# A change to a kernel

A Trainium2 kernel in raw Bass for eight cores. Each change is traced through the code before it is run; then its result is given, and at the end why.

## The inputs

From the reference program:

~~~python
kernel_name = 'mk_seq_postln_d1_jaxref_r8_8a362b'
~~~

The reference program's inputs, by name, type and shape, before any split over the cores:

~~~text
L0_attn_x: float32 [16, 512, 128]
L0_attn_Wq: float32 [128, 128]
L0_attn_bq: float32 [128]
L0_attn_Wk: float32 [128, 128]
L0_attn_bk: float32 [128]
L0_attn_Wv: float32 [128, 128]
L0_attn_bv: float32 [128]
L0_attn_Wo: float32 [128, 128]
L0_attn_bo: float32 [128]
L0_attn_Wks: float32 [128]
L0_attn_bks: float32 []
L0_ffn_gate_w: float32 [8, 128]
L0_ffn_w1: float32 [8, 128, 128]
L0_ffn_w2: float32 [8, 128, 128]
L0_ffn_w3: float32 [8, 128, 128]
L0_ffn_w1s: float32 [1, 128, 128]
L0_ffn_w2s: float32 [1, 128, 128]
L0_ffn_w3s: float32 [1, 128, 128]
~~~

## The kernel

This version passes the check below. Parts that the changes do not touch are left out, as marked.

~~~python
from contextlib import ExitStack
import numpy as np
import concourse.bass as bass
from concourse import mybir
ALU = mybir.AluOpType
ACT = mybir.ActivationFunctionType
F32 = mybir.dt.float32
BF16 = mybir.dt.bfloat16
F32R = mybir.dt.float32r
AX_X = mybir.AxisListType.X
CORES = 8
P = 128
BATCH, T, C = 16, 512, 128
SEQS = BATCH // CORES
HEADS = 16
HS = C // HEADS
KEEP = 64
QB = 64
NBLK = T // QB
NCAND = NBLK - 1
TURNS = SEQS * NBLK
EXPERTS = 8
# ... lines 23 to 28 left out
SCALE = 1.0 / HS ** 0.5
EPS = 1e-5
MASKED = -1e30
KVS = 2 * C + 1
HALVES = 2
SLOTS = HEADS // HALVES
PAIRS = SLOTS // 2
GRP = 4
VW = C + 2 * HS
VRING = 3
KRING = 3
# ... lines 40 to 46 stand in the diff
    r = np.arange(P)[:, None]
    c = np.arange(P)[None, :]
    u = r % QB
    t = {
        "ident": (r == c),
        "before": (r < c),
# ... lines 53 to 58 stand in the diff
        "odd": (r // HS % 2 == np.arange(2)[None, :]),
        "head": (r // HS % SLOTS == np.arange(SLOTS)[None, :]),
    }
    return np.concatenate([np.asarray(t[n], np.float32).reshape(P, w) for n, w in CONST_PARTS], axis=1)
def post_ln_layer(nc, x, x_t, wq_t, bq, w_kvs, b_kvs, wo_t, bo, gate_t, w1, w3, w2, consts, out):
    gate_dram = nc.dram_tensor("gate_dram", (UNITS, EXPERTS, UTOK), F32, kind="Internal").ap()
    with ExitStack() as ctx:
        def sb(name, shape, dt=F32):
            return ctx.enter_context(nc.sbuf_tensor(name, shape, dt))
        def bank(name):
            return ctx.enter_context(nc.psum_tensor(name, [P, 512], F32))
        def sem(name):
            return ctx.enter_context(nc.semaphore(name))
        table = sb("table", [P, sum(w for _, w in CONST_PARTS)])
        at, tables = 0, {}
        for n, w in CONST_PARTS:
            tables[n] = table[:, at:at + w]
            at += w
        ident = tables["ident"]
        ident_bf = sb("ident_bf", [P, P], BF16)
# ... lines 79 to 84 stand in the diff
        wkvs_sb = sb("wkvs_sb", [P, KVS])
        bias_all = sb("bias_all", [P, KVS])
        bias_new = sb("bias_new", [P, KVS])
        wo2 = sb("wo2", [P, 2, C])
        bo_sb = sb("bo_sb", [P, C])
        gate_w = sb("gate_w", [P, EXPERTS])
        w_hi = sb("w_hi", [P, 2, NE, HIDDEN], F32R)
        w_lo = sb("w_lo", [P, 2, NE, HIDDEN], F32R)
# ... lines 93 to 110 stand in the diff
        perm = sb("perm", [P, KEEP])
# ... lines 112 to 118 stand in the diff
        z1 = sb("z1", [P, UNITS, UT, C])
        stats = sb("stats", [P, 2, UT, 6])
        mv = sb("mv", [P, 2, UT, 2])
# ... lines 122 to 126 left out
        x1 = sb("x1", [P, UNITS, UT, C])
# ... lines 128 to 139 left out
        gate_b = [sb("gate_b", [P, EXPERTS, UTOK]),
                  qbd_bf[:].rearrange("p s k j q -> p (s k j q)").bitcast(F32).rearrange("p (e t) -> p e t", e=EXPERTS)]
        n_in = 2 * NE * HIDDEN
        arrivals = gate_b[0][:].rearrange("p e t -> p (e t)")
# ... lines 144 to 150 stand in the diff
        y_sb = xn_sb[:].rearrange("p s t c -> p (s t) c").rearrange("p (u j) c -> p u j c", j=UT)
        bank_a = [bank("bank_a0"), bank("bank_a1")]
        bank_b = [bank("bank_b0"), bank("bank_b1")]
# ... lines 154 to 160 stand in the diff
        gate_out = sem("gate_out")
        gate_in = [sem("gate_in0"), sem("gate_in1")]
        y_out = sem("y_out")
        q_done, kv_done, tp_done, count_done = sem("q_done"), sem("kv_done"), sem("tp_done"), sem("count_done")
        a_done, b_done, o_done, y_done = sem("a_done"), sem("b_done"), sem("o_done"), sem("y_done")
        x1t_done, logit_done, gatet_done = sem("x1t_done"), sem("logit_done"), sem("gatet_done")
# ... lines 167 to 173 stand in the diff
        tables_ready, ones_zeroed = sem("tables_ready"), sem("ones_zeroed")
        qbf_ready, qhi_ready, q_lo_done = sem("qbf_ready"), sem("qhi_ready"), sem("q_lo_done")
        kvs_ready, ties_done, beats_ready = sem("kvs_ready"), sem("ties_done"), sem("beats_ready")
        perm_ready, mask_ready, max_ready = sem("perm_ready"), sem("mask_ready"), sem("max_ready")
        rden_done, attn_ready, z1_ready = sem("rden_done"), sem("attn_ready"), sem("z1_ready")
        stats_done, mv_ready, x1_ready = sem("stats_done"), sem("mv_ready"), sem("x1_ready")
# ... lines 180 to 199 stand in the diff
                eng.wait_ge(s, count)
        def turn_of(i):
            return i % SEQS, i // SEQS
        def cand_of(k):
# ... lines 204 to 211 stand in the diff
            half = TILES // UNITS
            return t // half, half * s + t % half
        def mask_of(s, k):
            return mask0[:] if k == 0 else mask[:, s, k - 1, :]
        def banks_of(n):
            return bank_a if n % 2 == 0 else bank_b
# ... lines 218 to 220 left out
        @block.sync
        def _(sp):
            sp.dma_start(xt_sb[:, 0, :], x_t[0]).then_inc(xt_in[0], 16)
# ... lines 224 to 233 stand in the diff
                sp.wait_ge(gate_out, 16 * u + 16)
                if u == 0:
                    sp.wait_ge(w_lo_ready, len(W_PIECES))
                    sp.wait_ge(wo2_ready, 1)
                else:
                    sp.wait_ge(a_done, HALVES * TURNS)
                for part, e in enumerate((slice(0, GATES_FIRST), slice(GATES_FIRST, EXPERTS))):
                    sp.dma_start(gate_b[u][:, e, :].rearrange("p e t -> p (e t)"),
# ... lines 242 to 244 left out
            for u in range(UNITS):
                sp.wait_ge(y_ready, u + 1)
                for s in range(SEQS):
                    sp.dma_start(out[s].rearrange("(t p) c -> p t c", p=P)[:, half * u:half * (u + 1), :],
                                 y_sb[:, u, half * s:half * (s + 1), :]).then_inc(y_out, 16)
            sp.wait_ge(y_out, 16 * UNITS * SEQS)
        @block.gpsimd
# ... lines 252 to 273 stand in the diff
                pool.tensor_copy(
                    vals[:, s, c % VRING].rearrange("p (r w) -> p r w", w=VW)[:, :, 0:C].rearrange(
                        "p r (g m) -> p r g m", g=GRP)[:, :, :, 0:2 * HS],
                    kvs[:, s, c % 2, C:2 * C].rearrange("p (g r i) -> p r g i", g=GRP, r=2)).then_inc(vals_ready, 1)
            def weigh(i):
                pool.wait_ge(exp_done, HALVES * i + 2)
                e = probs[0:QB, i % 2]
                pool.tensor_tensor(e, e, tables["times"][0:QB, :].unsqueeze(1).to_broadcast([QB, HEADS, QB]),
                                   ALU.mult).then_inc(weighted, 1)
            def inverse_deviation(u, sets, moments_ready, added, ready):
                pool.wait_ge(moments_ready, u + 1)
                pool.tensor_tensor(var[:, sets], mv[:, sets, :, 1], eps[:], ALU.add).then_inc(added, 1)
                pool.wait_ge(added, u + 1)
                pool.tensor_tensor(rstd[:, sets], var[:, sets], minus_half[:], ALU.pow).then_inc(ready, 1)
            def scale_x(n):
# ... lines 289 to 293 left out
                wait(pool, x_lo_ready[n % 2], n // 2)
                pool.tensor_tensor(x_of(n), x1t[:, u, :], gate_b[u][:, ORDER[e], :], ALU.mult).then_inc(xe_ready, 1)
            def lower_x(n):
# ... lines 297 to 322 stand in the diff
                if 0 <= i - W_LO_AT < len(W_PIECES):
                    w, of = W_PIECES[i - W_LO_AT]
                    pool.wait_ge(w_hi_ready, i - W_LO_AT + 1)
                    pool.tensor_tensor(w_lo[:, w, of, :], w_in[:, w, of, :], w_hi[:, w, of, :], ALU.subtract).then_inc(w_lo_ready, 1)
# ... lines 327 to 338 left out
        def _(pe):
            def mm(out_, lhs, rhs, start=True, stop=True):
                return pe.matmul(out_, lhs, rhs, start=start, stop=stop, skip_group_check=True)
            m_read = [q_lo_done, 0]
            def use_bank_m(reader, count_after):
                wait(pe, *m_read)
                m_read[:] = reader, count_after
            def queries(s):
                pe.wait_ge(xt_in[s], 16)
                use_bank_m(q_lo_done, s + 1)
                mm(bank_m[:], wq_sb[:], xt_sb[:, s, :]).then_inc(q_done, 1)
            def project(s, c):
                if c == 1:
                    pe.wait_ge(xt_in[s], 16)
                    mm(bank_kv[s][:, 0:KVS], xt_sb[:, s, 0:P], wkvs_sb[:]).then_inc(kv_done, 1)
                    return
                pe.wait_ge(mask_ready, nth(s, c - 1))
                mm(bank_kv[s][KEEP:P, 0:KVS], xt_sb[:, s, QB * c:QB * (c + 1)], wkvs_sb[:])
                pe.wait_ge(perm_ready, nth(s, c - 1))
                mm(bank_kv[s][0:KEEP, 0:KVS], perm[:], kvs[:, s, (c - 1) % 2, :]).then_inc(kv_done, 1)
# ... lines 359 to 365 stand in the diff
                mm(bank_kv[s][:, 3 * P:4 * P], seen_bf[:], beats[:], stop=False)
                mm(bank_kv[s][:, 3 * P:4 * P], ident_bf[:], future_bf[:], start=False).then_inc(count_done, 1)
# ... lines 368 to 402 stand in the diff
                s, k = turn_of(i)
                c = cand_of(k)
                wait(pe, attn_ready, i)
                pe.wait_ge(vals_ready, nth(s, c))
                pe.wait_ge(exp_done, HALVES * i + 2)
                if k == 0:
                    pe.wait_ge(weighted, s + 1)
                for col in range(2):
                    for r in range(2):
                        for g in range(GRP):
                            rows = slice(32 * g, 32 * g + 32)
                            lhs = ones_pair[:, r, :] if col else vals[:, s, c % VRING, C * r + 32 * g:C * r + 32 * g + 32]
                            h = 4 * g + 2 * r
                            last = mm(bank_o[rows, P * col:P * (col + 1)], lhs,
                                      probs[:, i % 2, h:h + 2, :].rearrange("p h q -> p (h q)"),
                                      start=col == 0 and r == 0, stop=r == 1)
                last.then_inc(o_done, 1)
            def project_out(s, t):
                n = nth_tile(s, t)
                pe.wait_ge(attn_ready, SEQS * (2 * t + 1) + s + 1)
# ... lines 423 to 425 left out
                for h in range(2):
                    last = mm(bank_m[:, 0:C], attn[:, s, h].rearrange("p k q -> p (k q)"), wo2[:, h, :],
                              start=h == 0, stop=h == 1)
                last.then_inc(y_done, 1)
            def turn_x1(u):
                pe.wait_ge(x1_ready, u + 1)
                use_bank_m(x1t_ready, u + 1)
                for t in range(UT):
                    last = pe.transpose(bank_m[:, t * P:(t + 1) * P], x1[:, u, t, :], ident)
                last.then_inc(x1t_done, 1)
            def gate_logits(u):
                use_bank_m(lsub_ready, u + 1)
                for t in range(UT):
                    last = mm(bank_m[:, EXPERTS * t:EXPERTS * (t + 1)], x1t[:, u, t * P:(t + 1) * P], gate_w[:])
                last.then_inc(logit_done, 1)
            def turn_gates(u):
                pe.wait_ge(gate_ready, u + 1)
                use_bank_m(gate_rows_ready, u + 1)
                for t in range(UT):
                    last = pe.transpose(bank_m[0:EXPERTS, t * P:(t + 1) * P], gate[:, t, :], ident)
                last.then_inc(gatet_done, 1)
            def up(n):
                e = ORDER[n % NE]
                if n == 0:
                    pe.wait_ge(max_ready, HALVES * TURNS)
                    pe.wait_ge(w_lo_ready, len(W_PIECES))
                elif n == 1:
                    pe.wait_ge(exp_done, HALVES * TURNS)
# ... lines 454 to 456 left out
                hi, lo = x_hi[:, n % 2, :], x_lo[:, n % 2, :]
                for w, (bank_, done) in enumerate(zip(banks_of(n), (g_done, u_done))):
                    mm(bank_[:], w_hi[:, w, e, :], hi, stop=False)
                    mm(bank_[:], w_hi[:, w, e, :], lo, start=False, stop=False)
                    mm(bank_[:], w_lo[:, w, e, :], hi, start=False).then_inc(done, 1)
            def down(n):
                u, e = n // NE, n % NE
# ... lines 464 to 470 stand in the diff
                if e == NE - 1:
                    last.then_inc(ffn_done, 1)
            pe.wait_ge(wq_in, 16 * N_WQ)
            queries(0)
            pe.wait_ge(wkvs_in, 16)
            for s in range(SEQS):
                project(s, 1)
            pe.wait_ge(table_in, 16)
            turn(0, 1)
            pe.wait_ge(tables_ready, 1)
            for i in range(TURNS + 2):
                s, k = turn_of(i)
                s1, k1 = turn_of(i - 1)
                if 1 <= i and k1 + 2 <= NCAND:
                    turn(s1, k1 + 2)
                if i < TURNS:
                    logits_a(i)
                if i == 0:
                    queries(1)
                if i == 14:
                    turn_gates(0)
                if i < TURNS and k < NCAND:
                    count(s, k + 1)
                if 1 <= i <= TURNS:
# ... lines 495 to 504 stand in the diff
                    turn_x1(0)
                if i == 13:
                    gate_logits(0)
# ... lines 508 to 521 left out
                    turn_gates(1)
        @block.scalar
        def _(act):
# ... lines 525 to 559 stand in the diff
                               bank_b[g][:], ACT.Exp, scale=SCALE).then_inc(exp_done, 1)
            def copy_x1t(u):
                act.wait_ge(x1t_done, u + 1)
                act.wait_ge(kv_done, nth(SEQS - 1, NCAND))
                act.activation(x1t[:, u], bank_m[:], ACT.Copy).then_inc(x1t_ready, 1)
# ... lines 565 to 567 left out
            def copy_gates(u):
                act.wait_ge(gatet_done, u + 1)
                wait(act, gate_out, 16 * u)
# ... lines 571 to 577 stand in the diff
                else:
                    act.wait_ge(x1t_ready, n // NE + 1)
                act.activation(x_hi[:, n % 2, :], x_of(n), ACT.Copy).then_inc(x_hi_ready, 1)
            def tanh(n):
                act.wait_ge(g_done, n + 1)
                if n < 2:
# ... lines 584 to 605 stand in the diff
                    w, of = W_PIECES[i - W_HI_AT]
                    act.wait_ge(weights_in, 16 * N_WEIGHTS)
                    act.activation(w_hi[:, w, of, :], w_in[:, w, of, :], ACT.Copy).then_inc(w_hi_ready, 1)
# ... lines 609 to 623 left out
                    copy_gates(1)
        @block.vector
# ... lines 626 to 631 stand in the diff
            dve.wait_ge(table_in, 16)
            dve.tensor_copy(ident_bf[:], ident)
# ... lines 634 to 655 stand in the diff
                own = kvs[:, s, c % 2, 2 * C:KVS]
# ... lines 657 to 686 stand in the diff
                dve.reciprocal(rden[:].rearrange("p h q -> p (h q)"), bank_o[:, P:2 * P]).then_inc(rden_done, 1)
                dve.wait_ge(rden_done, i + 1)
                if k >= 2 and k % 2 == 0:
                    dve.wait_ge(y_done, nth_tile(s, k // 2 - 1))
                dve.tensor_tensor(attn[:, s, :, k % 2, :], bank_o[:, 0:P].rearrange("p (h q) -> p h q", h=2), rden[:],
                                  ALU.mult).then_inc(attn_ready, 1)
            def residual(s, t):
# ... lines 694 to 698 left out
                dve.tensor_tensor(z1[:, u, j, :], bank_m[:, 0:C], xn_sb[:, s, t, :], ALU.add).then_inc(z1_ready, 1)
            def moments(u, sets, z, summed, ready):
# ... lines 701 to 703 left out
                for t in range(UT):
                    last = dve.bn_aggr(mv[:, sets, t, :], stats[:, sets, t, :])
                last.then_inc(ready, 1)
# ... lines 707 to 709 left out
            def norm1(u):
                dve.wait_ge(rstd_ready, u + 1)
                for t in range(UT):
                    last = dve.tensor_scalar(x1[:, u, t, :], z1[:, u, t, :], mv[:, 0, t, 0:1], rstd[:, 0, t:t + 1],
                                             ALU.subtract, ALU.mult)
                last.then_inc(x1_ready, 1)
            def norm2_moments(u):
                dve.wait_ge(ffn_done, u + 1)
                dve.tensor_tensor(z2[:, u], bank_kv[u][:].rearrange("p (t c) -> p t c", c=C), x1[:, u], ALU.add).then_inc(z2_ready, 1)
                dve.wait_ge(z2_ready, u + 1)
                moments(u, 1, z2[:, u], stats2_done, mv2_ready)
            def norm2(u):
                dve.wait_ge(rstd2_ready, u + 1)
                for t in range(UT):
                    last = dve.tensor_scalar(y_sb[:, u, t, :], z2[:, u, t, :], mv[:, 1, t, 0:1], rstd[:, 1, t:t + 1],
                                             ALU.subtract, ALU.mult)
                last.then_inc(y_ready, 1)
# ... lines 727 to 729 left out
            def gates_shift(u):
                logits = bank_m[:, 0:UT * EXPERTS].rearrange("p (t e) -> p t e", e=EXPERTS)
                dve.wait_ge(logit_done, u + 1)
                dve.tensor_reduce(lmax[:], logits, AX_X, ALU.max).then_inc(gate_step, 1)
                dve.wait_ge(gate_step, GATE_STEPS * u + 1)
                dve.tensor_tensor(lsub[:], logits, lmax[:].unsqueeze(2).to_broadcast(over_e),
                                  ALU.subtract).then_inc(lsub_ready, 1)
# ... lines 737 to 741 left out
            def gates_softmax(u):
# ... lines 743 to 745 left out
                gate_chain(u, dve.tensor_tensor(score[:], lexp[:], linv[:].unsqueeze(2).to_broadcast(over_e), ALU.mult), 4)
                other, own = pairs_of_scores()
                gate_chain(u, dve.tensor_tensor(equal[:], other, own, ALU.is_equal), 5)
                ee = equal[:].rearrange("p t e f -> p t (e f)")
                gate_chain(u, dve.tensor_tensor(ee, ee, tables["lower8"].unsqueeze(1).to_broadcast(
                    [P, UT, EXPERTS ** 2]), ALU.mult), 6)
            def gates_choose(u):
                other, own = pairs_of_scores()
                gate_chain(u, dve.tensor_tensor(better[:], other, own, ALU.is_gt), 7)
                gate_chain(u, dve.tensor_tensor(better[:], better[:], equal[:], ALU.add), 8)
                gate_chain(u, dve.tensor_reduce(rank8[:], better[:], AX_X, ALU.add), 9)
# ... lines 757 to 764 stand in the diff
                gated = tanh_g[:, n % 2]
                bank_of_g, bank_of_u = banks_of(n)
                dve.scalar_tensor_tensor(gated, gated, 1.0, bank_of_g[:], ALU.add, ALU.mult).then_inc(gated_done, 1)
                dve.wait_ge(u_done, n + 1)
                dve.wait_ge(gated_done, n + 1)
                dve.scalar_tensor_tensor(hid[:, n % 2, :], gated, 0.5, bank_of_u[:], ALU.mult, ALU.mult).then_inc(hid_ready, 1)
# ... lines 771 to 808 stand in the diff
                    last.then_inc(wo2_ready, 1)
                if i == 11:
# ... lines 811 to 819 left out
            normalise(TURNS - 1)
# ... lines 821 to 863 left out
    for core in range(CORES):
# ... lines 865 to 872 left out
~~~

## The check

Each version is built for the chip and then run in the instruction-level simulator with its race detector on. The run must end, and the outputs must be finite and agree with the reference within bounds. A version can fail by a data race, a semaphore race, a deadlock, NaN or inf, wrong values, a read of memory that it has not written, or a refusal by the build. The simulator fills memory that was never written with NaN and refuses most reads of bytes that still belong to an earlier tile.

## Change 1, to the kernel above

~~~diff
--- before.py
+++ after.py
@@ -40,7 +40,8 @@
 SHARED = EXPERTS
 ORDER = [SHARED] + list(range(EXPERTS))
 N_UP = UNITS * NE
-CONST_PARTS = [("ident", P), ("before", P), ("seen", P), ("future", P), ("future0", P),
+BIG = -MASKED
+CONST_PARTS = [("ident", P), ("before", P), ("seen", P), ("future", P), ("future0", P), ("minus_same", P),
                ("slot", KEEP), ("times", QB), ("lower8", EXPERTS * EXPERTS), ("head", SLOTS),
                ("odd", 2)]
 def shape_constants():
@@ -53,6 +54,7 @@
         "seen": (r < KEEP) | (r - KEEP <= c % QB),
         "future": KEEP * (c - KEEP > u),
         "future0": (c > u),
+        "minus_same": -1 * (u == c % QB),
         "slot": np.broadcast_to(P - 1 - np.arange(KEEP), (P, KEEP)),
         "times": np.where(np.arange(QB)[None, :] == r, KEEP - np.arange(QB)[None, :], 1),
         "lower8": np.broadcast_to(np.tril(np.ones((EXPERTS, EXPERTS)), -1).reshape(1, -1), (P, EXPERTS ** 2)),
@@ -79,6 +81,8 @@
         negid_bf = sb("negid_bf", [P, P], BF16)
         seen_bf = sb("seen_bf", [P, P], BF16)
         future_bf = sb("future_bf", [P, P], BF16)
+        minus_same_bf = sb("minus_same_bf", [P, P], BF16)
+        too_many = sb("too_many", [P, 1])
         ones_pair = sb("ones_pair", [P, 2, 32])
         wq_sb = sb("wq_sb", [P, C])
         bq_sb = sb("bq_sb", [P, 1])
@@ -93,18 +97,15 @@
         w2_sb = sb("w2_sb", [P, NE, C])
         xt_sb = sb("xt_sb", [P, SEQS, T])
         xn_sb = sb("xn_sb", [P, SEQS, TILES, C])
-        q_hi = sb("q_hi", [P, SEQS, T], F32R)
-        q_lo = sb("q_lo", [P, SEQS, T], F32R)
+        q_hl = sb("q_hl", [P, SEQS, NBLK, 2, QB], F32R)
         q_bf = sb("q_bf", [P, SEQS, T], BF16)
-        qbd_hi = sb("qbd_hi", [P, SEQS, NBLK, SLOTS, QB], F32R)
-        qbd_lo = sb("qbd_lo", [P, SEQS, NBLK, SLOTS, QB], F32R)
+        qbd_hl = sb("qbd_hl", [P, SEQS, NBLK, 2, SLOTS, QB], F32R)
         qbd_bf = sb("qbd_bf", [P, SEQS, NBLK, SLOTS, QB], BF16)
         kvs = sb("kvs", [P, SEQS, 2, KVS])
         vals = sb("vals", [P, SEQS, VRING, 2 * VW])
-        kt = sb("kt", [P, HALVES, P])
-        kt_hi = sb("kt_hi", [P, SEQS, KRING, HALVES, P], F32R)
-        kt_lo = sb("kt_lo", [P, SEQS, KRING, HALVES, P], F32R)
-        kt_bf = sb("kt_bf", [P, SEQS, KRING, HALVES, P], BF16)
+        kt_hi = sb("kt_hi", [P, SEQS, KRING, P], F32R)
+        kt_lo = sb("kt_lo", [P, SEQS, KRING, P], F32R)
+        kt_bf = sb("kt_bf", [P, SEQS, KRING, P], BF16)
         ties = sb("ties", [P, P])
         beats = sb("beats", [P, P], BF16)
         wins = sb("wins", [P, 1])
@@ -112,7 +113,7 @@
         mask0 = sb("mask0", [P, P], BF16)
         mask = sb("mask", [P, SEQS, NCAND, P], BF16)
         rowmax = sb("rowmax", [P, 2, HALVES, PAIRS])
-        maxmask = sb("maxmask", [P, HALVES, PAIRS, P], BF16)
+        maxmask = sb("maxmask", [P, 2, HALVES, PAIRS, P], BF16)
         probs = sb("probs", [P, 2, HEADS, QB])
         rden = sb("rden", [P, 2, QB])
         attn = sb("attn", [P, SEQS, 2, 2, QB])
@@ -144,7 +145,8 @@
         w_in = arrivals[:, 0:n_in].rearrange("p (w e h) -> p w e h", w=2, e=NE)
         wo_in = arrivals[:, n_in:n_in + C]
         xe = sb("xe", [P, 2, UTOK])
-        x_hi, x_lo = q_hi, q_lo
+        halves_of_x = q_hl[:].rearrange("p s k v q -> p s (k v q)").rearrange("p s (w t) -> p s w t", w=2)
+        x_hi, x_lo = halves_of_x[:, :, 0, :], halves_of_x[:, :, 1, :]
         tanh_g = probs[:, 0].rearrange("p h q -> p (h q)").rearrange("p (b t) -> p b t", t=UTOK)
         hid = probs[:, 1].rearrange("p h q -> p (h q)").rearrange("p (b t) -> p b t", t=UTOK)
         z2 = z1
@@ -154,7 +156,8 @@
         bank_kv = [bank("bank_kv0"), bank("bank_kv1")]
         bank_o = bank("bank_o")
         bank_m = bank("bank_m")
-        wq_in, wkvs_in, bias_in = sem("wq_in"), sem("wkvs_in"), sem("bias_in")
+        wq_in, wkvs_in, bias_in, late_bias_in = sem("wq_in"), sem("wkvs_in"), sem("bias_in"), sem("late_bias_in")
+        spread_bf_in, spread_hl_in = [sem("spread_bf_in0"), sem("spread_bf_in1")], [sem("spread_hl_in0"), sem("spread_hl_in1")]
         table_in, weights_in = sem("table_in"), sem("weights_in")
         xt_in = [sem(f"xt_in{s}") for s in range(SEQS)]
         xn_in = sem("xn_in")
@@ -167,7 +170,7 @@
         g_done, u_done, ffn_done = sem("g_done"), sem("u_done"), sem("ffn_done")
         q_ready, kt_ready, exp_done = sem("q_ready"), sem("kt_ready"), sem("exp_done")
         qlo_ready, maxmask_ready = sem("qlo_ready"), sem("maxmask_ready")
-        dve_maxmask_ready = sem("dve_maxmask_ready")
+        qbd_zeroed = sem("qbd_zeroed")
         x1t_ready, lexp_ready, gate_rows_ready = sem("x1t_ready"), sem("lexp_ready"), sem("gate_rows_ready")
         tanh_done, x_hi_ready, w_hi_ready = sem("tanh_done"), sem("x_hi_ready"), sem("w_hi_ready")
         wo2_ready = sem("wo2_ready")
@@ -180,20 +183,20 @@
         gate_step, lsub_ready, gate_ready = sem("gate_step"), sem("lsub_ready"), sem("gate_ready")
         gated_done, hid_ready, x_lo_ready = sem("gated_done"), sem("hid_ready"), [sem("x_lo_ready0"), sem("x_lo_ready1")]
         z2_ready, stats2_done, mv2_ready, y_ready = sem("z2_ready"), sem("stats2_done"), sem("mv2_ready"), sem("y_ready")
-        half_set, vals_zeroed, kt_zeroed = sem("half_set"), sem("vals_zeroed"), sem("kt_zeroed")
-        kt_lo_ready, vals_ready = sem("kt_lo_ready"), sem("vals_ready")
+        half_set, vals_zeroed = sem("half_set"), sem("vals_zeroed")
+        kt_lo_ready, kt_hi_ready, vals_ready = sem("kt_lo_ready"), sem("kt_hi_ready"), sem("vals_ready")
         weighted, res_ready, w_lo_ready = sem("weighted"), sem("res_ready"), sem("w_lo_ready")
         var_done, rstd_ready = sem("var_done"), sem("rstd_ready")
         var2_done, rstd2_ready, xe_ready = sem("var2_done"), sem("rstd2_ready"), sem("xe_ready")
-        N_WQ, N_WEIGHTS = 2, 7
+        N_WQ, N_WEIGHTS = 2, 5
         GATES_FIRST = 2
         HALF_ROWS = [slice(P // HALVES * g, P // HALVES * (g + 1)) for g in range(HALVES)]
-        ACT_PAIRS = [PAIRS, PAIRS - 2]
         FIRST = 2
-        N_SPREADS = SEQS * (NBLK - FIRST + 1)
+        SPREAD = 16 * HEADS
+        ZEROING = 3
         W_PIECE = NE // 3
         W_PIECES = [(w, slice(e, e + W_PIECE)) for w in range(2) for e in range(0, NE, W_PIECE)]
-        W_HI_AT, W_LO_AT = 4, 5
+        W_HI_AT, W_LO_AT = 7, 8
         BY_POOL = (6,)
         def wait(eng, s, count):
             if count > 0:
@@ -204,8 +207,8 @@
             return max(k, 1)
         def nth(s, c):
             return SEQS * (c - 1) + s + 1
-        def nth_spread(s, k):
-            return SEQS * max(k - FIRST + 1, 0) + s + 1
+        def head_rows(h):
+            return slice(HS * h, HS * (h + 1))
         def nth_tile(s, t):
             return SEQS * t + s + 1
         def place(s, t):
@@ -224,10 +227,22 @@
             sp.dma_start(wkvs_sb[:], w_kvs).then_inc(wkvs_in, 16)
             sp.dma_start(table[:], consts).then_inc(table_in, 16)
             sp.dma_start(xt_sb[:, 1, :], x_t[1]).then_inc(xt_in[1], 16)
-            for dst, src in [(w_in[:, 0], w1), (w_in[:, 1], w3), (w2_sb[:], w2), (wo_in, wo_t), (gate_w[:], gate_t)]:
-                sp.dma_start(dst, src).then_inc(weights_in, 16)
             for s in range(SEQS):
                 sp.dma_start(xn_sb[:, s], x[s].rearrange("(t p) c -> p t c", p=P)).then_inc(xn_in, 16)
+            sp.wait_ge(qbd_zeroed, ZEROING)
+            for s in range(SEQS):
+                sp.wait_ge(q_ready, s + 1)
+                for h in range(HEADS):
+                    sp.dma_start(qbd_bf[head_rows(h), s, FIRST:NBLK, h % SLOTS, :],
+                                 q_bf[head_rows(h), s, FIRST * QB:T].rearrange("p (k q) -> p k q", q=QB)
+                                 ).then_inc(spread_bf_in[s], 16)
+                sp.wait_ge(q_lo_done, s + 1)
+                for h in range(HEADS):
+                    sp.dma_start(qbd_hl[head_rows(h), s, FIRST:NBLK, :, h % SLOTS, :].rearrange("p k v q -> p (k v) q").bitcast(F32),
+                                 q_hl[head_rows(h), s, FIRST:NBLK].rearrange("p k v q -> p (k v) q").bitcast(F32)
+                                 ).then_inc(spread_hl_in[s], 16)
+            for dst, src in [(wo_in, wo_t), (gate_w[:], gate_t), (w_in[:, 0], w1), (w_in[:, 1], w3), (w2_sb[:], w2)]:
+                sp.dma_start(dst, src).then_inc(weights_in, 16)
             for u in range(UNITS):
                 sp.wait_ge(gate_rows_ready, u + 1)
                 sp.dma_start(gate_dram[u], gate_rows[:]).then_inc(gate_out, 16)
@@ -252,22 +267,30 @@
         def _(pool):
             pool.memset(minus_half[:], -0.5).then_inc(half_set, 1)
             pool.memset(eps[:], EPS).then_inc(half_set, 1)
-            pool.memset(kt_bf[:], 0.0).then_inc(kt_zeroed, 1)
-            pool.memset(kt_hi[:].bitcast(F32), 0.0).then_inc(kt_zeroed, 1)
-            pool.memset(kt[:], 0.0).then_inc(kt_zeroed, 1)
+            pool.memset(too_many[:], -(KEEP - 0.5) * BIG).then_inc(half_set, 1)
             pool.memset(vals[:], 0.0).then_inc(vals_zeroed, 1)
-            pool.wait_ge(half_set, 2)
+            pool.memset(qbd_hl[:, 0, FIRST:NBLK].bitcast(F32), 0.0).then_inc(qbd_zeroed, 1)
+            pool.memset(qbd_hl[:, 1, FIRST:NBLK - 3].bitcast(F32), 0.0).then_inc(qbd_zeroed, 1)
+            pool.wait_ge(half_set, 3)
             pool.wait_ge(vals_zeroed, 1)
-            pool.wait_ge(kt_zeroed, 3)
-            def spread(src, dst, s, blocks, done):
-                shape = [P, blocks.stop - blocks.start, SLOTS, QB]
+            def spread_lo(s):
+                shape = [P, FIRST, SLOTS, QB]
                 pool.tensor_tensor(
-                    dst[:, s, blocks],
-                    src[:, s].rearrange("p (k q) -> p k q", q=QB)[:, blocks].unsqueeze(2).to_broadcast(shape),
-                    tables["head"].unsqueeze(1).unsqueeze(3).to_broadcast(shape), ALU.mult).then_inc(done, 1)
-            def split_keys(s, c):
-                pool.wait_ge(kt_ready, nth(s, c))
-                pool.tensor_tensor(kt_lo[:, s, c % KRING], kt[:], kt_hi[:, s, c % KRING], ALU.subtract).then_inc(kt_lo_ready, 1)
+                    qbd_hl[:, s, 0:FIRST, 1], q_hl[:, s, 0:FIRST, 1].unsqueeze(2).to_broadcast(shape),
+                    tables["head"].unsqueeze(1).unsqueeze(3).to_broadcast(shape), ALU.mult).then_inc(qlo_ready, 1)
+            def chosen(s, c):
+                pool.wait_ge(beats_ready, nth(s, c))
+                wait(pool, kv_done, nth(s, c) - 1 if c > 1 else s)
+                pool.tensor_scalar(perm[:], tables["slot"], wins[:], None, ALU.is_equal).then_inc(perm_ready, 1)
+            def max_less_mask(i):
+                s, k = turn_of(i)
+                if k > 0:
+                    pool.wait_ge(mask_ready, nth(s, k))
+                for g in range(HALVES):
+                    pool.wait_ge(max_ready, HALVES * i + g + 1)
+                    wait(pool, b_done, HALVES * (i - 2) + g + 1 if i > 1 else 0)
+                    pool.tensor_tensor(maxmask[:, i % 2, g], rowmax[:, i % 2, g].unsqueeze(2).to_broadcast([P, PAIRS, P]),
+                                       mask_of(s, k).unsqueeze(1).to_broadcast([P, PAIRS, P]), ALU.add).then_inc(maxmask_ready, 1)
             def spread_values(s, c):
                 pool.wait_ge(kvs_ready, nth(s, c))
                 wait(pool, o_done, SEQS * (c - VRING) + s + 1 if c > VRING else 0)
@@ -297,26 +320,25 @@
                 pool.wait_ge(x_hi_ready, n + 1)
                 pool.tensor_tensor(x_lo[:, n % 2, :], x_of(n), x_hi[:, n % 2, :], ALU.subtract).then_inc(x_lo_ready[n % 2], 1)
             pool.wait_ge(table_in, 16)
-            for s in range(SEQS):
+            def begin(s):
                 pool.wait_ge(q_lo_done, s + 1)
-                spread(q_lo, qbd_lo, s, slice(0, FIRST), qlo_ready)
-                split_keys(s, 1)
+                spread_lo(s)
                 spread_values(s, 1)
+            begin(0)
             for i in range(TURNS + 2):
                 s, k = turn_of(i)
+                if i < TURNS and k + 1 < NCAND:
+                    chosen(s, k + 1)
+                if i == 1:
+                    begin(1)
+                if 1 <= i and turn_of(i - 1)[1] + 2 <= NCAND:
+                    spread_values(turn_of(i - 1)[0], turn_of(i - 1)[1] + 2)
                 if i in (1, 2):
                     weigh(i - 1)
-                if 1 <= i and turn_of(i - 1)[1] + 2 <= NCAND:
-                    s1, k1 = turn_of(i - 1)
-                    split_keys(s1, k1 + 2)
-                    spread_values(s1, k1 + 2)
-                if i < TURNS and k + FIRST < NBLK:
-                    blocks = slice(k + FIRST, k + FIRST + 1)
-                    pool.wait_ge(qbf_ready, nth_spread(SEQS - 1, 0))
-                    spread(q_bf, qbd_bf, s, blocks, qbf_ready)
-                    spread(q_lo, qbd_lo, s, blocks, qlo_ready)
+                if i < TURNS:
+                    max_less_mask(i)
                 if i in (3, 4):
-                    pool.wait_ge(weights_in, 16 * N_WEIGHTS)
+                    pool.wait_ge(late_bias_in, 32)
                     pool.wait_ge(xn_in, 16 * SEQS)
                     pool.tensor_tensor(xn_sb[:, i - 3], xn_sb[:, i - 3], bo_sb[:].unsqueeze(1).to_broadcast([P, TILES, C]),
                                        ALU.add).then_inc(res_ready, 1)
@@ -359,7 +381,7 @@
             def turn(s, c):
                 pe.wait_ge(kvs_ready, nth(s, c))
                 pe.transpose(bank_kv[s][:, 3 * P:4 * P], kvs[:, s, c % 2, 2 * C:KVS].to_broadcast([P, P]), ident)
-                use_bank_m(kt_ready, nth(s, c))
+                use_bank_m(kt_lo_ready, nth(s, c))
                 pe.transpose(bank_m[:, 0:P], kvs[:, s, c % 2, 0:C], ident).then_inc(tp_done, 1)
             def count(s, c):
                 pe.wait_ge(beats_ready, nth(s, c))
@@ -368,35 +390,47 @@
             def logits_a(i):
                 s, k = turn_of(i)
                 c = cand_of(k)
-                pe.wait_ge(qbf_ready, nth_spread(s, k))
+                if k < FIRST:
+                    pe.wait_ge(qbf_ready, s + 1)
+                else:
+                    pe.wait_ge(spread_bf_in[s], SPREAD)
                 pe.wait_ge(kt_ready, nth(s, c))
                 if k > 0:
                     pe.wait_ge(mask_ready, nth(s, k))
                 for g in range(HALVES):
                     wait(pe, max_ready, HALVES * (i - 1) + g + 1 if i else 0)
-                    mm(bank_a[g][:], ident_bf[:], mask_of(s, k).unsqueeze(1).to_broadcast([P, PAIRS, P]), stop=False)
-                    for p in range(PAIRS):
+                    rows = HALF_ROWS[g]
+                    mm(bank_a[g][:], minus_same_bf[rows, :], mask_of(s, k)[rows, :].unsqueeze(1).to_broadcast([P // HALVES, PAIRS, P]),
+                       stop=False)
+                for p in range(PAIRS):
+                    for g in range(HALVES):
+                        rows = HALF_ROWS[g]
                         last = mm(bank_a[g][:, p * P:(p + 1) * P],
-                                  qbd_bf[:, s, k, 2 * p:2 * p + 2, :].rearrange("p h q -> p (h q)"),
-                                  kt_bf[:, s, c % KRING, g], start=False, stop=p == PAIRS - 1)
-                    last.then_inc(a_done, 1)
+                                  qbd_bf[rows, s, k, 2 * p:2 * p + 2, :].rearrange("p h q -> p (h q)"),
+                                  kt_bf[rows, s, c % KRING, :], start=False, stop=p == PAIRS - 1)
+                        if p == PAIRS - 1:
+                            last.then_inc(a_done, 1)
             def logits_b(i):
                 s, k = turn_of(i)
                 c = cand_of(k)
-                pe.wait_ge(qhi_ready, nth_spread(s, k))
-                pe.wait_ge(qlo_ready, nth_spread(s, k))
+                if k < FIRST:
+                    pe.wait_ge(qhi_ready, s + 1)
+                    pe.wait_ge(qlo_ready, s + 1)
+                else:
+                    pe.wait_ge(spread_hl_in[s], SPREAD)
                 pe.wait_ge(kt_lo_ready, nth(s, c))
+                for n, (k_, v) in enumerate(((kt_hi, 0), (kt_hi, 1), (kt_lo, 0))):
+                    for g in range(HALVES):
+                        if n == 0:
+                            wait(pe, exp_done, HALVES * (i - 1) + g + 1 if i else 0)
+                        rows = HALF_ROWS[g]
+                        mm(bank_b[g][:], k_[rows, s, c % KRING, :], qbd_hl[rows, s, k, v].rearrange("p h q -> p (h q)"),
+                           start=n == 0, stop=False)
                 for g in range(HALVES):
-                    wait(pe, exp_done, HALVES * (i - 1) + g + 1 if i else 0)
-                    for n, (k_, q_) in enumerate(((kt_hi, qbd_hi), (kt_hi, qbd_lo), (kt_lo, qbd_hi))):
-                        mm(bank_b[g][:], k_[:, s, c % KRING, g], q_[:, s, k].rearrange("p h q -> p (h q)"),
-                           start=n == 0, stop=False)
                     pe.wait_ge(maxmask_ready, HALVES * i + g + 1)
-                    if g == 1:
-                        pe.wait_ge(dve_maxmask_ready, i + 1)
                     for p in range(PAIRS):
                         last = mm(bank_b[g][:, p * P:(p + 1) * P],
-                                  maxmask[:, g, p], negid_bf[:],
+                                  maxmask[:, i % 2, g, p], negid_bf[:],
                                   start=False, stop=p == PAIRS - 1)
                     last.then_inc(b_done, 1)
             def values(i):
@@ -464,7 +498,7 @@
                 pe.wait_ge(hid_ready, n + 1)
                 if e == 0:
                     pe.wait_ge(mask_ready, nth(SEQS - 1, NCAND))
-                    pe.wait_ge(kt_ready, nth(SEQS - 1, NCAND))
+                    pe.wait_ge(kt_lo_ready, nth(SEQS - 1, NCAND))
                 for t in range(UT):
                     last = mm(bank_kv[u][:, t * C:(t + 1) * C], hid[:, n % 2, t * P:(t + 1) * P], w2_sb[:, ORDER[e], :],
                               start=e == 0 and t == 0, stop=e == NE - 1)
@@ -495,10 +529,10 @@
                     logits_b(i - 1)
                 if i >= 4 and turn_of(i - 4)[1] % 2 == 1:
                     project_out(turn_of(i - 4)[0], turn_of(i - 4)[1] // 2)
+                if i == 0:
+                    turn(1, 1)
                 if i < TURNS and k + 2 <= NCAND:
                     project(s, k + 2)
-                if i == 0:
-                    turn(1, 1)
                 if i >= TURNS:
                     up(i - TURNS)
                 if i == 12:
@@ -525,35 +559,26 @@
             act.dma_start(wq_sb[:], wq_t).then_inc(wq_in, 16)
             act.dma_start(bq_sb[:], bq).then_inc(wq_in, 16)
             act.dma_start(bias_all[:], b_kvs.to_broadcast([P, KVS])).then_inc(bias_in, 16)
-            act.dma_start(bias_new[KEEP:P, :], b_kvs.to_broadcast([P - KEEP, KVS])).then_inc(weights_in, 16)
-            act.dma_start(bo_sb[:], bo.to_broadcast([P, C])).then_inc(weights_in, 16)
-            act.wait_ge(half_set, 2)
+            act.dma_start(bias_new[KEEP:P, :], b_kvs.to_broadcast([P - KEEP, KVS])).then_inc(late_bias_in, 16)
+            act.dma_start(bo_sb[:], bo.to_broadcast([P, C])).then_inc(late_bias_in, 16)
+            act.wait_ge(half_set, 3)
             act.activation(warm[:], eps[:], ACT.Exp)
             act.wait_ge(wq_in, 16 * N_WQ)
             def queries(s):
                 act.wait_ge(q_done, s + 1)
                 act.activation(q_bf[:, s], bank_m[:], ACT.Identity, bias=bq_sb[:])
-                act.activation(q_hi[:, s], bank_m[:], ACT.Identity, bias=bq_sb[:]).then_inc(q_ready, 1)
+                act.activation(q_hl[:, s, :, 0, :], bank_m[:].rearrange("p (k q) -> p k q", q=QB), ACT.Identity,
+                               bias=bq_sb[:]).then_inc(q_ready, 1)
             def keys(s, c):
                 act.wait_ge(tp_done, nth(s, c))
-                wait(act, kt_lo_ready, nth(s, c) - 1)
                 if c > KRING:
                     act.wait_ge(b_done, HALVES * (SEQS * (c - KRING) + s + 1))
-                if (s, c) == (0, 1):
-                    act.wait_ge(kt_zeroed, 3)
-                for g, rows in enumerate(HALF_ROWS):
-                    act.activation(kt_bf[rows, s, c % KRING, g], bank_m[rows, 0:P], ACT.Copy)
-                    act.activation(kt_hi[rows, s, c % KRING, g], bank_m[rows, 0:P], ACT.Copy)
-                    last = act.activation(kt[rows, g], bank_m[rows, 0:P], ACT.Copy)
-                last.then_inc(kt_ready, 1)
-            def max_less_mask(i, g):
-                s, k = turn_of(i)
-                act.wait_ge(max_ready, HALVES * i + g + 1)
-                wait(act, b_done, HALVES * (i - 1) + g + 1 if i else 0)
-                for p in range(ACT_PAIRS[g]):
-                    last = act.activation(maxmask[:, g, p], mask_of(s, k), ACT.Identity,
-                                          bias=rowmax[:, i % 2, g, p:p + 1], scale=-1.0)
-                last.then_inc(maxmask_ready, 1)
+                act.activation(kt_hi[:, s, c % KRING, :], bank_m[:, 0:P], ACT.Copy).then_inc(kt_hi_ready, 1)
+                act.activation(kt_bf[:, s, c % KRING, :], bank_m[:, 0:P], ACT.Copy).then_inc(kt_ready, 1)
+            def masks(s, c):
+                act.wait_ge(count_done, nth(s, c))
+                act.activation(mask[:, s, c - 1, :], bank_kv[s][:, 3 * P:4 * P], ACT.Relu, bias=too_many[:],
+                               scale=BIG).then_inc(mask_ready, 1)
             def exps(i, g):
                 act.wait_ge(b_done, HALVES * i + g + 1)
                 act.activation(probs[:, i % 2, SLOTS * g:SLOTS * (g + 1)].rearrange("p h q -> p (h q)"),
@@ -571,7 +596,10 @@
                 act.activation(gate_rows[:], bank_m[0:EXPERTS, :], ACT.Copy).then_inc(gate_rows_ready, 1)
             def upper_x(n):
                 if n < 2:
-                    act.wait_ge(qhi_ready, N_SPREADS)
+                    act.wait_ge(qhi_ready, SEQS)
+                    act.wait_ge(qlo_ready, SEQS)
+                    act.wait_ge(spread_hl_in[n], SPREAD)
+                    act.wait_ge(b_done, HALVES * SEQS * FIRST)
                 wait(act, u_done, n - 1)
                 if n % NE:
                     act.wait_ge(xe_ready, n - n // NE)
@@ -584,22 +612,23 @@
                     act.wait_ge(o_done, TURNS - 1)
                 wait(act, hid_ready, n - 1)
                 act.activation(tanh_g[:, n % 2], banks_of(n)[0][:], ACT.Tanh, scale=0.5).then_inc(tanh_done, 1)
-            for s in range(SEQS):
-                queries(s)
-                keys(s, 1)
+            queries(0)
+            keys(0, 1)
+            queries(1)
             for i in range(TURNS + 1):
                 if 1 <= i and turn_of(i - 1)[1] + 2 <= NCAND:
                     keys(turn_of(i - 1)[0], turn_of(i - 1)[1] + 2)
                 if i == 14:
                     copy_gates(0)
+                if i < TURNS and turn_of(i)[1] < NCAND:
+                    masks(turn_of(i)[0], turn_of(i)[1] + 1)
+                if i == 0:
+                    keys(1, 1)
                 for g in range(HALVES):
                     if i >= 1:
                         exps(i - 1, g)
                 if i == 13:
                     exp_gates(0)
-                for g in range(HALVES):
-                    if i < TURNS:
-                        max_less_mask(i, g)
                 if i == 12:
                     copy_x1t(0)
                 if 0 <= i - W_HI_AT < len(W_PIECES):
@@ -626,6 +655,8 @@
         def _(dve):
             dve.memset(ones_pair[:], 0.0).then_inc(ones_zeroed, 1)
             dve.memset(bias_new[0:KEEP, :], 0.0)
+            dve.memset(qbd_bf[:, :, FIRST:NBLK].rearrange("p s k h q -> p s (k h q)").bitcast(F32), 0.0)
+            dve.memset(qbd_hl[:, 1, NBLK - 3:NBLK].bitcast(F32), 0.0).then_inc(qbd_zeroed, 1)
             dve.wait_ge(ones_zeroed, 1)
             for r in range(2):
                 dve.memset(ones_pair[:, r, 2 * HS * r:2 * HS * (r + 1)], 1.0)
@@ -634,22 +665,32 @@
             dve.tensor_scalar(negid_bf[:], ident, -1.0, None, ALU.mult)
             dve.tensor_copy(seen_bf[:], tables["seen"])
             dve.tensor_copy(future_bf[:], tables["future"])
-            dve.tensor_scalar(mask0[:], tables["future0"], MASKED, None, ALU.mult).then_inc(tables_ready, 1)
-            def spread(src, dst, s, blocks, done):
-                from_ = src[:, s].rearrange("p (k q) -> p k q", q=QB)[:, blocks]
-                shape = [P, blocks.stop - blocks.start, SLOTS, QB]
-                dve.tensor_tensor(dst[:, s, blocks], from_.unsqueeze(2).to_broadcast(shape),
+            dve.tensor_copy(minus_same_bf[:], tables["minus_same"])
+            dve.tensor_scalar(mask0[:], tables["future0"], BIG, None, ALU.mult).then_inc(tables_ready, 1)
+            def spread(from_, to, done):
+                shape = [P, FIRST, SLOTS, QB]
+                dve.tensor_tensor(to, from_.unsqueeze(2).to_broadcast(shape),
                                   tables["head"].unsqueeze(1).unsqueeze(3).to_broadcast(shape), ALU.mult).then_inc(done, 1)
+            def spread_bf(s):
+                spread(q_bf[:, s, 0:FIRST * QB].rearrange("p (k q) -> p k q", q=QB), qbd_bf[:, s, 0:FIRST], qbf_ready)
+            def spread_hi(s):
+                spread(q_hl[:, s, 0:FIRST, 0], qbd_hl[:, s, 0:FIRST, 0], qhi_ready)
             def split_q(s):
                 dve.wait_ge(q_ready, s + 1)
-                dve.scalar_tensor_tensor(q_lo[:, s], bank_m[:], bq_sb[:], q_hi[:, s], ALU.add, ALU.subtract).then_inc(q_lo_done, 1)
+                dve.scalar_tensor_tensor(q_hl[:, s, :, 1, :], bank_m[:].rearrange("p (k q) -> p k q", q=QB), bq_sb[:],
+                                         q_hl[:, s, :, 0, :], ALU.add, ALU.subtract).then_inc(q_lo_done, 1)
+            def split_keys(s, c):
+                dve.wait_ge(kt_hi_ready, nth(s, c))
+                dve.wait_ge(kt_ready, nth(s, c))
+                dve.tensor_tensor(kt_lo[:, s, c % KRING, :], bank_m[:, 0:P], kt_hi[:, s, c % KRING, :],
+                                  ALU.subtract).then_inc(kt_lo_ready, 1)
             def candidates(s, c):
                 dve.wait_ge(kv_done, nth(s, c))
                 if c > 2:
                     dve.wait_ge(vals_ready, nth(s, c - 2))
                 bias = bias_all if c == 1 else bias_new
                 if c == 2 and s == 0:
-                    dve.wait_ge(weights_in, 16 * N_WEIGHTS)
+                    dve.wait_ge(late_bias_in, 32)
                 dve.tensor_tensor(kvs[:, s, c % 2, :], bank_kv[s][:, 0:KVS], bias[:], ALU.add).then_inc(kvs_ready, 1)
             def ranks(s, c):
                 dve.wait_ge(tp_done, nth(s, c))
@@ -657,30 +698,16 @@
                 others = bank_kv[s][:, 3 * P:4 * P]
                 dve.scalar_tensor_tensor(ties[:], others, own, tables["before"], ALU.is_equal, ALU.mult).then_inc(ties_done, 1)
                 dve.wait_ge(ties_done, nth(s, c))
+                wait(dve, count_done, nth(s, c) - 1)
+                wait(dve, perm_ready, min(nth(s, c) - 1, SEQS * (NCAND - 1)))
                 dve.scalar_tensor_tensor(beats[:], others, own, ties[:], ALU.is_lt, ALU.add,
                                          accum_out=wins[:]).then_inc(beats_ready, 1)
-                if c < NCAND:
-                    dve.wait_ge(beats_ready, nth(s, c))
-                    dve.tensor_scalar(perm[:], tables["slot"], wins[:], None, ALU.is_equal).then_inc(perm_ready, 1)
-            def masks(s, c):
-                dve.wait_ge(count_done, nth(s, c))
-                dve.tensor_scalar(mask[:, s, c - 1, :], bank_kv[s][:, 3 * P:4 * P], KEEP - 0.5, MASKED,
-                                  ALU.is_ge, ALU.mult).then_inc(mask_ready, 1)
             def maxima(i):
                 wait(dve, maxmask_ready, HALVES * (i - 1))
-                wait(dve, dve_maxmask_ready, i - 1)
                 for g in range(HALVES):
                     dve.wait_ge(a_done, HALVES * i + g + 1)
                     dve.tensor_reduce(rowmax[:, i % 2, g], bank_a[g][:].rearrange("p (a j) -> p a j", a=PAIRS),
                                       AX_X, ALU.max).then_inc(max_ready, 1)
-            def max_less_mask(i):
-                s, k = turn_of(i)
-                dve.wait_ge(max_ready, HALVES * (i + 1))
-                wait(dve, b_done, HALVES * i)
-                for p in range(ACT_PAIRS[1], PAIRS):
-                    last = dve.tensor_scalar(maxmask[:, 1, p], mask_of(s, k), -1.0, rowmax[:, i % 2, 1, p:p + 1],
-                                              ALU.mult, ALU.add)
-                last.then_inc(dve_maxmask_ready, 1)
             def normalise(i):
                 s, k = turn_of(i)
                 dve.wait_ge(o_done, i + 1)
@@ -757,8 +784,6 @@
                 dve.scalar_tensor_tensor(gate[:], rank8[:], 1.5, score[:], ALU.is_lt, ALU.mult).then_inc(gate_ready, 1)
             def lower_x(n):
                 dve.wait_ge(x_hi_ready, n + 1)
-                if n < 2:
-                    dve.wait_ge(qlo_ready, N_SPREADS)
                 dve.tensor_tensor(x_lo[:, n % 2, :], x_of(n), x_hi[:, n % 2, :], ALU.subtract).then_inc(x_lo_ready[n % 2], 1)
             def hidden(n):
                 dve.wait_ge(tanh_done, n + 1)
@@ -771,38 +796,36 @@
             dve.wait_ge(bias_in, 16)
             candidates(0, 1)
             split_q(0)
-            spread(q_bf, qbd_bf, 0, slice(0, FIRST), qbf_ready)
+            spread_bf(0)
+            split_keys(0, 1)
             candidates(1, 1)
-            spread(q_hi, qbd_hi, 0, slice(0, FIRST), qhi_ready)
+            spread_hi(0)
             for i in range(TURNS + 2):
                 s, k = turn_of(i)
                 if i < TURNS and k < NCAND:
                     ranks(s, k + 1)
-                if i < TURNS:
-                    maxima(i)
-                if i < TURNS and k < NCAND:
-                    masks(s, k + 1)
-                if i == 12:
-                    norm1(0)
-                if i == 13:
-                    gates_shift(0)
+                if 1 <= i and turn_of(i - 1)[1] + 2 <= NCAND:
+                    split_keys(turn_of(i - 1)[0], turn_of(i - 1)[1] + 2)
                 if i > TURNS:
                     lower_x(2)
                 if i >= 3:
                     normalise(i - 3)
                 if i < TURNS:
-                    max_less_mask(i)
+                    maxima(i)
+                if i == 12:
+                    norm1(0)
+                if i == 13:
+                    gates_shift(0)
+                if i == 0:
+                    split_q(1)
+                    spread_bf(1)
+                    split_keys(1, 1)
+                    spread_hi(1)
                 if i < TURNS and k + 2 <= NCAND:
                     candidates(s, k + 2)
                 if i >= 4 and turn_of(i - 4)[1] % 2 == 1:
                     residual(turn_of(i - 4)[0], turn_of(i - 4)[1] // 2)
-                if i == 0:
-                    split_q(1)
-                    spread(q_bf, qbd_bf, 1, slice(0, FIRST), qbf_ready)
-                    spread(q_hi, qbd_hi, 1, slice(0, FIRST), qhi_ready)
-                if i < TURNS and k + FIRST < NBLK:
-                    spread(q_hi, qbd_hi, s, slice(k + FIRST, k + FIRST + 1), qhi_ready)
-                if i == 4:
+                if i == 5:
                     dve.wait_ge(weights_in, 16 * N_WEIGHTS)
                     for h in range(2):
                         last = dve.tensor_scalar(wo2[:, h, :], wo_in, tables["odd"][:, h:h + 1], None, ALU.mult)
~~~

### Trace

1. Hunks in order.
 - Constants gain `minus_same`; buffers `minus_same_bf` and `too_many` are added.
 - `q_hi/q_lo` and `qbd_hi/qbd_lo` merge into `q_hl` and `qbd_hl`. `kt` goes, `kt_hi/lo/bf` lose the HALVES axis, and `maxmask` gets two slots.
 - `x_hi/x_lo` become views of `q_hl`. Semaphores `late_bias_in`, `spread_bf_in`, `spread_hl_in`, `qbd_zeroed` and `kt_hi_ready` arrive.
 - SP spreads q for blocks 2..7 with 64 DMAs; the weights come later.
 - Pool takes `perm` and all of `maxmask`. DVE takes the key split. ACT takes the masks.
 - PE logits contract over 64 rows, and the loop orders change.

2. Space. Per partition, `kt` frees 1024 bytes, `kt_hi`+`kt_lo` 6144 and `kt_bf` 1536. `maxmask` adds 2048, and `minus_same` adds 512+256 plus a few bytes. The net falls.

3. Mask arithmetic. ACT writes `Relu(BIG*count - 63.5*BIG)`. Count 63 gives 0; count 64 gives 5e29; the largest count stays near 1e32, finite in bf16. `mask0` is BIG or 0. In `logits_a`, `minus_same_bf[rows]` has -1 at u == c%64, so output row m receives -mask[64g + m%64]. The mask rows repeat with period 64, because `seen` uses `c % QB` and `future0` uses `r % QB`. In `logits_b`, `maxmask` = rowmax + mask goes through `negid_bf`. Every sign agrees.

4. Half-row contraction. Head h sits on rows 8h..8h+7 in slot h%8. Rows 0..63 hold heads 0..7, and rows 64..127 hold heads 8..15. The other slots of those rows are zero, by the `head` table for blocks 0,1 and by memset for 2..7. Do the two row tiles share a bank? Group g writes only `bank_a[g]` or `bank_b[g]`, so the different-row-tile collision given in the Trainium skill's PSUM page does not arise. Each bank begins with a 512-column matmul with start, then accumulates.

5. Zeroing against DMA. The pieces are s=0 blocks 2..7, s=1 blocks 2..4 (Pool), and s=1 blocks 5..7 (DVE, after its `qbd_bf` memset). `sp.wait_ge(qbd_zeroed, ZEROING)` needs all three increments. The DVE queue is FIFO, so the third covers the `qbd_bf` memset too. DMA destinations are eight distinct partitions per head in blocks 2..7, disjoint from the 0:FIRST writes by DVE and Pool. The merged (k v) step is 512 elements on the destination and 64 on the source, both regular. Both sides are bitcast to F32, so no cast is asked of HWDGE.

6. Spread semaphores. Sixteen DMAs of 16 give 256 = `SPREAD` per s. PE waits only for the full total, so a partial count from mixed DMAs cannot satisfy it. The first reader is turn 4 (k=2). SP sources wait `q_ready`, then `q_lo_done`.

7. `bank_m`. PE order is queries(0), turn(0,1), queries(1), turn(1,1). The waits are q_lo_done 1, kt_lo_ready 1, q_lo_done 2, and then kt_lo_ready 2 before turn(0,2). Does kt_lo_ready cover ACT's reads? `split_keys` waits both `kt_hi_ready` and `kt_ready`, hence both copies ended before DVE reads, and PE follows DVE. DVE has one PSUM input there, with `kt_hi` in SBUF, which is legal.

8. First trip for a cycle. DVE runs candidates(0,1), split_q(0), spread_bf(0), split_keys(0,1), candidates(1,1), spread_hi(0), ranks(0,1), maxima(0), split_q(1). PE's queries(1) needs only kt_lo_ready 1. Then count(0,1) needs beats 1, turn(1,1) needs q_lo_done 2, and project(0,2) needs mask_ready 1 and perm_ready 1. ACT's masks(0,1) follows count, then keys(1,1) follows turn(1,1). DVE's split_keys(1,1) follows that, and candidates(0,2) follows project. Pool's chosen(0,1) comes after begin(0), which needs only q_lo_done 1 and kvs_ready 1. No cycle.

9. `perm` reuse. At trip i chosen writes perm number i+1; number i is read by the project with kv_done i+2. The explicit wait reaches only i (or s when c==1), which looks short. However, beats_ready i+1 comes from DVE's ranks in trip i, after `candidates` in trip i-1 waited kv_done i+2. For i=1 that is candidates(0,2) with kv_done 3. The order holds transitively.

10. `wins` and `beats`. The next ranks waits `perm_ready` m-1, capped at 12. There are 12 perms (c=1..6 for two sequences), so m=14 does not hang. It also waits `count_done` m-1 before rewriting `beats`.

11. `bank_kv`. ranks reads after tp_done; count waits beats_ready; ACT masks waits count_done; project waits mask_ready; candidates waits kv_done; turn waits kvs_ready. One engine at a time.

12. `maxmask` and `rowmax`. Slot i%2 is rewritten after b_done 2(i-2)+g+1. DVE maxima(i) waits maxmask_ready 2(i-1), covering turn i-2 in the same rowmax slot. For k=0 `mask0` precedes max_ready in DVE order; for k>0 Pool waits mask_ready.

13. Key ring. keys for c>3 waits b_done through turn (c-3, s), and logits_a of that turn precedes its logits_b on PE. DVE's `kt_lo` write follows ACT's wait.

14. Middle trip i=6. PE's turn needs kvs_ready 8, set by DVE in trip 5. DVE ranks needs tp_done 7, set in PE trip 5. split_keys follows that turn; maxima(6) follows logits_a(6), needing mask_ready 5. normalise(3) now precedes maxima(6). The line calling `values` is not shown, but its printed body waits nothing from maxima(6).

15. Late trips. norm1 at 12 still follows maxima(12), and the deviation it needs stands ahead of Pool's max_less_mask(12), which therefore cannot block it. gates_shift(0) still meets PE's gate_logits at 13.

16. Weights. `weights_in` gets five DMAs, 80; `late_bias_in` two, 32. The w_hi pieces run at ACT trips 7..12 and w_lo at Pool 8..13. gate_b[0] still waits six w_lo pieces and wo2_ready.

17. `x_hi/x_lo` over `q_hl`. Readers of `q_hl` are spread_hi, spread_lo, the DMAs and split_q. upper_x waits qhi 2, qlo 2 and spread_hl_in[n]; lower_x follows x_hi_ready. That replaces the removed qlo wait.

18. Weighing. No fault was followed to failure. The riskiest access is Pool's overwrite of `perm`, closed by DVE's `dve.wait_ge(kv_done, nth(s, c))` in candidates before the next beats_ready. A smaller risk is the interleaved v=0/v=1 writes by DVE and Pool, which are disjoint bytes. A pass is forecast.

Verdict before the run: it passes the check (chance of passing: 80 in 100).

### Result

The version passed the check.

## Why change 1 passed

A near version failed with a data race:

~~~text
RaceCondition: Single-core race (core 0)
WRITE(wins) without proper synchronization with prior op READ(wins) which is Pool instruction #73, but this WRITE is only synchronized with Pool instructions through #72.
Prior Instruction I-337 :  PL TensorScalarPtr wait:S[kv_done]>=12 out=[dt.float32@perm_set:[[64, 128], [1, 64]]] in=[dt.float32@table_set+768:[[970, 128], [1, 64]], dt.float32@wins_set:[[1, 128], [1, 1]]] op0=AluOpType.is_equal reverse0=False op1=AluOpType.bypass reverse1=False apply_transpose=False is_tensor_scalar_addr=False is_scalar_tensor_tensor=False is_tensor_tensor_scan=False negate_second_output=False  update:S[perm_ready]++1
[cut]
~~~

From that version to this one:

~~~diff
--- before.py
+++ after.py
@@ -328,5 +328,5 @@
             for i in range(TURNS + 2):
                 s, k = turn_of(i)
-                if i < TURNS and k < NCAND:
+                if i < TURNS and k + 1 < NCAND:
                     chosen(s, k + 1)
                 if i == 1:
~~~

The narrowest place is `wins`. DVE writes it through `accum_out=wins[:]` in `ranks`, and Pool now reads it in `chosen`. The guard is `wait(dve, perm_ready, min(nth(s, c) - 1, SEQS * (NCAND - 1)))`, whose cap is 2 × 6 = 12. The rule comes from the code: the cap is sound only if Pool makes exactly 12 readings. `if i < TURNS and k + 1 < NCAND:` gives c = 1..6 for two sequences, which is 12. `project` needs no more, since its last `perm_ready` wait is nth(1, 6) = 12.

The near version tested `k < NCAND`, so `chosen(0, 7)` also ran in trip 12. The message prints that Pool read: `wait:S[kv_done]>=12`, and nth(0, 7) - 1 = 12. The printed part of the message does not name the write's line. The only printed write of `wins` is in `ranks`, and reading 13 itself waits for `beats_ready` 13, so the only such write after it is `ranks(1, 7)` in trip 13, number 14, which waits min(13, 12) = 12 and so misses reading 13. That fits "only synchronized with Pool instructions through #72" against the read at #73. By the message no other wait of DVE before that write covers the reading, the `rstd_ready` wait of `norm1(0)` in trip 12 included, whose place in Pool's order is not printed; `maxima(13)` comes later in the queue and waits only for `maxmask_ready` 24. In the passing version readings 13 and 14 do not exist.

Before the change DVE itself read `wins` for `perm`, after its own `beats_ready` wait, and before the next overwrite it passed its own `ties_done` wait in the next `ranks`, whose increment comes from a DVE instruction behind that read, so no cross-engine wait was needed.

The trace in hindsight. The forecast was right. Step 10 decided it: it set the cap of 12 against "12 perms (c=1..6 for two sequences)", the equality that the near version broke. Step 18 named the overwrite of `perm` as the riskiest access; step 9's chain does close that (number i, kv_done i+2). The pass agrees with the closures of steps 8 and 14 on a cycle and of step 7 on `bank_m` in the simulator; it settles nothing about the chip. Step 14 rests partly on an unseen `values` call and says so. Step 15 rests on unseen lines for where Pool computes the deviation, and step 16 on NE, which is also left out.

To carry over. When a reader of a buffer moves to another engine and the writer's wait is capped by a count, count how often the reader's loop guard lets it run, and check that the last runs are covered by the cap.
